# A change to a kernel

A Trainium2 kernel in raw Bass. Each change is traced through the code before it is run; then its result is given, and at the end why.

## The inputs

From the reference program:

~~~python
kernel_name = 'mk_flamingo_gated_d1_seqx_r8_94e512'
~~~

The reference program's inputs, by name, type and shape:

~~~text
x: float32 [16, 128, 128]
ctx_768: float32 [16, 120, 96]
g_xattn: float32 [1]
g_ffn: float32 [1]
L0_xattn_ln1_g: float32 [128]
L0_xattn_ln1_b: float32 [128]
L0_xattn_ln2_g: float32 [96]
L0_xattn_ln2_b: float32 [96]
L0_xattn_Wq: float32 [128, 128]
L0_xattn_bq: float32 [128]
L0_xattn_Wk: float32 [96, 128]
L0_xattn_bk: float32 [128]
L0_xattn_Wv: float32 [96, 128]
L0_xattn_bv: float32 [128]
L0_xattn_Wo: float32 [128, 128]
L0_xattn_bo: float32 [128]
L0_ffn_wqkv: float32 [2, 128, 1536]
L0_ffn_q_scale: float32 [2, 64]
L0_ffn_k_scale: float32 [2, 64]
L0_ffn_wo: float32 [2, 512, 128]
L0_ffn_ln_g: float32 [2, 128]
L0_ffn_ln_b: float32 [2, 128]
L0_ffn_w1: float32 [2, 128, 682]
L0_ffn_b1: float32 [2, 682]
L0_ffn_w2: float32 [2, 341, 128]
L0_ffn_b2: float32 [2, 128]
~~~

## The kernel

This version passes the check below. Parts that the changes do not touch are left out, as marked.

~~~python
from contextlib import ExitStack
import numpy as np
import concourse.bass as bass
from concourse import mybir
F32 = mybir.dt.float32
F32R = mybir.dt.float32r
ALU = mybir.AluOpType
ACT = mybir.ActivationFunctionType
AX = mybir.AxisListType
B, N, D = 16, 128, 128
NC, DC = 120, 96
HEADS, DH, W = 8, 64, 64
INNER = HEADS * DH
PAIRS = HEADS // 2
DEPTH = 2
HID = int(D * 4 * 2 / 3)
CH = [(0, 128), (128, 128), (256, HID - 256)]
GB = 4
NG = B // GB
# ... lines 20 to 44 left out
def build(nc, x, ctx_768, g_xattn, g_ffn, ln1_g, ln1_b, ln2_g, ln2_b, Wq, bq, Wk, bk, Wv, bv, Wo, bo,
          wqkv, q_scale, k_scale, wo, ln_g, ln_b, w1, b1, w2, b2, rot, mask, ident, out):
    ctx = ExitStack()
    with ctx:
        def sb(name, shape, dt=F32):
            return ctx.enter_context(nc.sbuf_tensor(name, shape, dt))
        def sem(name):
            return ctx.enter_context(nc.semaphore(name))
        def sem2(name):
            return [sem(name + "0"), sem(name + "1")]
        def sb2(name, shape, dt=F32):
            return [sb(name + "0", shape, dt), sb(name + "1", shape, dt)]
        shared = sb("shared", [128, 6 * 2 * INNER])
        class Carve:
            def __init__(self):
                self.at = 0
# ... lines 61 to 65 left out
                return v.rearrange("p (a b) -> p a b", a=shape[0]) if len(shape) == 2 else v
        idn = sb("idn", [128, 128])
# ... lines 68 to 73 stand in the diff
        eps2t = sb("eps2t", [128, 1])
        wq_s, wo_s = sb("wq_s", [D, D]), sb("wo_s", [D, D])
        wk_s, wv_s = sb("wk_s", [DC, D]), sb("wv_s", [DC, D])
        cols = sb("cols", [128, 8])
        bvb, bob = sb("bvb", [128, D]), sb("bob", [128, D])
# ... lines 79 to 82 left out
        wqkv_lo = sb("wqkv_lo", [D, DEPTH * 3 * INNER], F32R)
        wo_raw = sb("wo_raw", [128, DEPTH, PAIRS, D])
        w1_raw = sb("w1_raw", [D, DEPTH, 2 * HID])
        w2_raw = sb("w2_raw", [128, DEPTH, 3, D])
        lgb = sb("lgb", [128, 3, DEPTH])
        b1_raw = sb("b1_raw", [128, DEPTH, 6])
        b1_all = sb("b1_all", [128, DEPTH, 6])
# ... lines 90 to 105 stand in the diff
        lnv, lnc, r1, rc = (sb(n, [128, GB]) for n in ("lnv", "lnc", "r1", "rc"))
        bst2, mv2 = sb("bst2", [128, GB, 6]), sb("mv2", [128, GB, 2])
        lnv2, r2 = sb("lnv2", [128, GB]), sb("r2", [128, GB])
        cut = Carve()
        zx, zc = cut(N, GB, D), cut(NC, GB, DC)
        x1T, c1T = cut(D, GB * N), cut(DC, GB, NC)
        xqT, xkT, xv = cut(D, GB, N), cut(D, GB, NC), cut(NC, GB, D)
# ... lines 113 to 121 left out
        cut = Carve()
# ... lines 123 to 125 left out
        qT, kT = sb2("qT", [128, PAIRS, N]), sb2("kT", [128, PAIRS, N])
        vv = sb2("vv", [N, INNER])
        sm1, sm0 = sb2("sm1", [128, PAIRS, 128]), sb2("sm0", [128, PAIRS, W])
        zo = sm1[1]
        nm = sb2("nm", [128, 8])
        p1, p0 = sb2("p1", [128, PAIRS, 128]), sb2("p0", [128, PAIRS, W])
        psum_ = sb2("psum_", [128, 8])
# ... lines 133 to 148 stand in the diff
                             "ld_cols", "ld_b", "ld_bg", "ld_wqkv"))
        cst_v = sem("cst_v")
        cst_g = sem("cst_g")
        tanh_done = sem("tanh_done")
        tab_done = sem("tab_done")
        wsplit = sem("wsplit")
        b1_ps, b1_done = sem("b1_ps"), sem("b1_done")
        xbias = sem("xbias")
        x_st, x_rs, x_z, x_zT, x_1T, x_c1T = (sem(n) for n in ("x_st", "x_rs", "x_z", "x_zT", "x_1T", "x_c1T"))
        x_q_ps, x_k_ps, x_v_ps, x_q, x_k, x_v = (sem(n) for n in ("x_q_ps", "x_k_ps", "x_v_ps", "x_q", "x_k", "x_v"))
# ... lines 159 to 165 stand in the diff
        sq_done, ss_sum, ss_ready, ln_done, r_ready = (sem2(n) for n in ("sq_done", "ss_sum", "ss_ready", "ln_done", "r_ready"))
        qn_ready, v_ready, c_ready, s_ready, rot_ready = (sem2(n) for n in ("qn_ready", "v_ready", "c_ready", "s_ready", "rot_ready"))
        rT_ps, qT_ready, kT_ready = (sem2(n) for n in ("rT_ps", "qT_ready", "kT_ready"))
# ... lines 169 to 199 stand in the diff
                both(g, True)
            both(NG - 2, False)
            last(NG - 1)
        def apart(carrier, s, value, k):
            if carrier is nc.gpsimd:
                carrier.wait_ge(s, value)
                carrier.tensor_tensor(mark_g[:], ones[:, 0:1], ones[:, 1:2], ALU.mult)
# ... lines 207 to 209 left out
        def h_of(b):
            return xs[:, bass.ds(b, 1), 0:N].rearrange("p o n -> p (o n)")
# ... lines 212 to 214 left out
        def _(sp):
# ... lines 216 to 218 left out
            sp.dma_start(idn[:], ident).then_inc(ld_st, 16)
            sp.dma_start(wq_s[:], Wq).then_inc(ld_st, 16)
            sp.dma_start(wo_s[:], Wo).then_inc(ld_st, 16)
# ... lines 222 to 225 left out
            sp.dma_start(wo_raw[:], wo.rearrange("l (c p) n -> p l c n", p=128)).then_inc(ld_w, 16)
# ... lines 227 to 238 left out
        def _(pool):
# ... lines 240 to 249 left out
            T, C = nc.gpsimd.tensor_tensor, nc.gpsimd.tensor_copy
# ... lines 251 to 278 left out
            def step(at, on):
                if on(2):
                    m = at(2)
                    j = m.j
                    pool.wait_ge(s_ready[j], 4 * m.g + 4)
                    for s in range(2):
                        part = slice(s * INNER, (s + 1) * INNER)
                        pool.wait_ge(c_ready[j], 2 * m.g + s + 1)
                        T(qr[j][:, part], rc1[j][:, part], rs1[j][:, part], ALU.add).then_inc(rot_ready[j], 1)
                if on(1):
                    m = at(1)
                    j = m.j
                    pool.wait_ge(ri_ready[j], m.g + 1)
                    nc.gpsimd.tensor_tensor(p1[j][:], p1[j][:], pri[j][:, 0:4].unsqueeze(2).to_broadcast([128, PAIRS, 128]),
                                            ALU.mult).then_inc(pn_ready[j], 1)
                    nc.gpsimd.tensor_tensor(p0[j][:], p0[j][:], pri[j][:, 4:8].unsqueeze(2).to_broadcast([128, PAIRS, W]),
                                            ALU.mult).then_inc(pn_ready[j], 1)
                if on(3):
                    m = at(3)
                    j, q4 = m.j, qn[m.j][:].rearrange("p (s h u d) -> p s h u d", s=2, h=HEADS, u=2)
                    s4 = rs1[j][:].rearrange("p (s h u d) -> p s h u d", s=2, h=HEADS, u=2)
                    apart(nc.gpsimd, qn_ready[j], m.g + 1, 0)
                    for s in range(2):
                        for u in range(2):
# ... lines 303 to 326 stand in the diff
            pe.wait_ge(ld_c0, 16 * 3)
            pe.wait_ge(ld_st, 16 * 3)
            def qkv(m, part):
                done = (qk_ps, qk_ps, v_ps)[part]
                whi = wqkv_hi[:, bass.ds(m.layer * 3 * INNER + part * INNER, INNER)]
                wlo = wqkv_lo[:, bass.ds(m.layer * 3 * INNER + part * INNER, INNER)]
                j = m.j
                mm(ps[:, part, :], h_hi[j][:], whi, start=True, stop=False)
# ... lines 335 to 341 stand in the diff
            def tokens_T(g):
                pe.wait_ge(x_z, 2 * GB * g + GB)
                for i in range(GB):
                    last = tr(ps[:, 0, i * 128:i * 128 + 128], zx[:, i, :], idn[:])
# ... lines 346 to 351 left out
            def q_in(g):
                pe.wait_ge(x_1T, g + 1)
                mm(ps[:, 2, :], wq_s[:], x1T[:], start=True, stop=True).then_inc(x_q_ps, 1)
            def k_in(g):
                pe.wait_ge(x_c1T, g + 1)
                mm(ps[:, 3, 0:GB * NC], wk_s[:], c1T[:].rearrange("p b n -> p (b n)"), start=True, stop=True).then_inc(x_k_ps, 1)
# ... lines 358 to 388 left out
            def first(g):
# ... lines 390 to 406 left out
            def last_group(g):
                probs_T(g)
                pe.wait_ge(wsplit, 2)
                first_qk(0)
                mix(g)
# ... lines 412 to 417 stand in the diff
                            k = l * 6 + s * 3 + c
                            last = mm(ps[0:m, 3, k:k + 1], w1_raw[:, l, s * HID + o:s * HID + o + m], lgb[:, 1, l:l + 1],
# ... lines 420 to 434 stand in the diff
                if on(0):
                    m = at(0)
# ... lines 437 to 439 left out
                        pe.wait_ge(kT_ready[at(1).j], at(1).g + 1)
                    pe.wait_ge(pn_ready[j], 2 * m.g + 2)
# ... lines 442 to 449 stand in the diff
                    last.then_inc(pt_ps[j], 1)
                if on(1):
                    m = at(1)
                    j = m.j
                    if not on(0):
                        pe.wait_ge(qT_ready[j], m.g + 1)
                        pe.wait_ge(kT_ready[j], m.g + 1)
                        mm(ps[:, TQ, 0:2], idn[:], idn[:, 0:2], start=True, stop=True)
                    for c in range(PAIRS):
                        for a in (0, 64):
# ... lines 460 to 465 stand in the diff
                                      start=True, stop=True)
                    last.then_inc(s_ps[j], 1)
# ... lines 468 to 474 left out
                if on(-1):
# ... lines 476 to 494 stand in the diff
                    qkv(at(2), 2)
# ... lines 496 to 516 left out
                if on(-1):
                    m = at(-1)
                    j = m.j
                    pe.wait_ge(d2_ready[j], m.g + 1)
                    mm(ps[:, S0, VAR], ones[:], dsq[j][:], start=True, stop=True).then_inc(var_ps[j], 1)
                if on(2):
# ... lines 523 to 525 left out
                    for c in range(PAIRS):
                        last = tr(ps[:, TQ, c * 128:(c + 1) * 128], qr[j][:, c * 128:(c + 1) * 128], idn[:])
                    last.then_inc(rT_ps[j], 1)
                    pe.wait_ge(rot_ready[j], 2 * m.g + 2)
                    for c in range(PAIRS):
# ... lines 531 to 555 stand in the diff
                if g >= 2:
                    pe.wait_ge(ot_ready[j], g // 2)
                for i in range(GB):
                    last = tr(ps[:, j, i * 128:(i + 1) * 128], stg[j][:, i, :], idn[:])
# ... lines 560 to 587 stand in the diff
        def _(act):
            A = nc.scalar.activation
            for k, (v, n) in enumerate(((ln1_g, D), (ln1_b, D), (ln2_g, DC), (ln2_b, DC), (bq, D), (bk, D))):
                act.dma_start(cols[0:n, k:k + 1], v.rearrange("(p o) -> p o", o=1)).then_inc(ld_cols, 16)
            act.wait_ge(ld_gate, 16 * 2)
            A(tg[:], gates[:], ACT.Tanh).then_inc(tanh_done, 1)
            nc.scalar.preload_act_table_set("natural_log_exp_and_others")
            act.wait_ge(cst_v, 5)
            def squares(m, s):
                act.wait_ge(qk_ps[m.j], 2 * m.g + s + 1)
                A(sqr[m.j][:, s * INNER:(s + 1) * INNER], ps[:, s, :], ACT.Square).then_inc(sq_done[m.j], 1)
            def norms_ln(m):
                act.wait_ge(ss_ready[m.j], m.g + 1)
                A(lns[m.j][:], ssc[m.j][:], ACT.Ln, scale=LN_SCALE).then_inc(ln_done[m.j], 1)
            def norms_exp(m):
                act.wait_ge(ln_done[m.j], m.g + 1)
                A(rr[m.j][:], lns[m.j][:], ACT.Exp, scale=-0.5, bias=backt[:]).then_inc(r_ready[m.j], 1)
            def norms(g):
                act.wait_ge(x_st, 16 * g + 16)
                A(lnv[:], mv[:, :, 1], ACT.Ln, bias=eps2t[:], scale=1.0 + EPS).then_inc(x_rs, 1)
                A(lnc[0:NC, :], cmv[0:NC, :, 1], ACT.Ln, bias=epst[0:NC, :]).then_inc(x_rs, 1)
                act.wait_ge(x_rs, 4 * g + 2)
                A(r1[:], lnv[:], ACT.Exp, scale=-0.5).then_inc(x_rs, 1)
                A(rc[0:NC, :], lnc[0:NC, :], ACT.Exp, scale=-0.5).then_inc(x_rs, 1)
# ... lines 612 to 635 left out
            def context_affine(g):
                act.wait_ge(x_zT, 2 * g + 2)
                A(c1T[:].rearrange("p b n -> p (b n)"), ps[0:DC, 1, 0:GB * NC], ACT.Identity, scale=cols[0:DC, 2:3],
                  bias=cols[0:DC, 3:4]).then_inc(x_c1T, 1)
            def k_out(g):
                act.wait_ge(x_k_ps, g + 1)
                A(xkT[:].rearrange("p b n -> p (b n)"), ps[:, 3, 0:GB * NC], ACT.Identity, bias=cols[:, 5:6]).then_inc(x_k, 1)
            def first(g):
# ... lines 644 to 651 left out
                A(wqkv_hi[:], wqkv_raw[:].rearrange("p l n -> p (l n)"), ACT.Copy).then_inc(wsplit, 1)
            def both(g, more):
# ... lines 654 to 661 left out
                exps(g + 1)
# ... lines 663 to 673 stand in the diff
                if on(-2):
                    m = at(-2)
                    j = m.j
                    act.wait_ge(var_ps[j], m.g + 1)
                    A(lnl[j][:], ps[:, S0, VAR], ACT.Ln, bias=epst[:]).then_inc(lnl_done[j], 1)
                if on(1):
# ... lines 680 to 682 left out
                    A(vv[j][:], ps[:, VB, :], ACT.Copy).then_inc(v_ready[j], 1)
                if on(-2):
                    m = at(-2)
                    j = m.j
                    act.wait_ge(lnl_done[j], m.g + 1)
                    A(rstd[j][:], lnl[j][:], ACT.Exp, scale=-0.5).then_inc(rstd_ready[j], 1)
                if on(0):
# ... lines 690 to 692 left out
                    A(pT1[j][:].rearrange("p c n -> p (c n)"), ps[:, TQ, :], ACT.Copy).then_inc(pt_ready[j], 1)
                    act.wait_ge(pt_ps[j], 2 * m.g + 2)
                    for u in range(2):
                        A(pT0[j][:, u, :, :].rearrange("p c n -> p (c n)"), ps[u * W:(u + 1) * W, TK, 0:256],
                          ACT.Copy).then_inc(pt_ready[j], 1)
                if on(1):
                    m = at(1)
                    j = m.j
                    for c in range(PAIRS):
                        act.wait_ge(sm_ready[j], 8 * m.g + c + 1)
                        A(p1[j][:, c, :], sm1[j][:, c, :], ACT.Exp, bias=nm[j][:, c:c + 1], scale=-1.0,
                          accum_out=psum_[j][:, c:c + 1]).then_inc(p_done[j], 1)
                if on(3):
# ... lines 706 to 711 stand in the diff
                    for c in range(PAIRS):
                        act.wait_ge(sm_ready[j], 8 * m.g + 4 + c + 1)
                        A(p0[j][:, c, :], sm0[j][:, c, :], ACT.Exp, bias=nm[j][:, 4 + c:5 + c], scale=-1.0,
                          accum_out=psum_[j][:, 4 + c:5 + c]).then_inc(p_done[j], 1)
                if on(0):
# ... lines 717 to 719 left out
                    A(oT[j][:].rearrange("p c n -> p (c n)"), ps[:, OB, :], ACT.Copy).then_inc(oT_ready[j], 1)
# ... lines 721 to 724 left out
                if on(2):
# ... lines 726 to 728 left out
                    A(qT[j][:].rearrange("p c n -> p (c n)"), ps[:, TQ, :], ACT.Copy).then_inc(qT_ready[j], 1)
                    act.wait_ge(rT_ps[j], 2 * m.g + 2)
                    A(kT[j][:].rearrange("p c n -> p (c n)"), ps[:, TK, :], ACT.Copy).then_inc(kT_ready[j], 1)
            def unshifted(g):
# ... lines 733 to 736 left out
                act.wait_ge(f_upd, 2 * NG * (DEPTH - 1) + 2 * g + 3)
                A(stg[j][0:64, :, :], lo, ACT.Copy).then_inc(st_ready[j], 1)
                act.wait_ge(f_upd, 2 * NG * (DEPTH - 1) + 2 * g + 4)
                A(stg[j][64:128, :, :], hi, ACT.Copy).then_inc(st_ready[j], 1)
            for layer in range(DEPTH):
                pipeline(act, layer, step, before={-1: lambda: results(NG - 1)} if layer == 0 else {})
                nc.scalar.preload_act_table_set("gelu_and_others")
# ... lines 744 to 777 stand in the diff
                    norms_exp(m)
            for g in range(1, NG):
                unshifted(g)
        @block.vector
        def _(dve):
            V = nc.vector
            V.memset(ones[:], 1.0 / D).then_inc(cst_v, 1)
            V.memset(epst[:], EPS).then_inc(cst_v, 1)
            V.memset(mark_v[:, 7:8], 0.0).then_inc(f_upd, 2)
# ... lines 787 to 792 stand in the diff
                j = m.j
                V.tensor_copy(h_hi[j][:], h_of(m.b)).then_inc(h_hi_ok[j], 1)
                dve.wait_ge(h_hi_ok[j], m.g + 1)
                V.tensor_tensor(h_lo[j][:], h_of(m.b), h_hi[j][:].bitcast(F32), ALU.subtract).then_inc(h_ready[j], 1)
            def squared_norms(m):
                dve.wait_ge(sq_done[m.j], 2 * m.g + 2)
                V.tensor_reduce(ss[m.j][:], sqr[m.j][:].rearrange("p (h d) -> p h d", d=DH), AX.X, ALU.add).then_inc(ss_sum[m.j], 1)
                dve.wait_ge(ss_sum[m.j], m.g + 1)
                V.tensor_scalar(ssc[m.j][:], ss[m.j][:], 1e-24, None, ALU.max).then_inc(ss_ready[m.j], 1)
            def over_norms(m):
                dve.wait_ge(r_ready[m.j], m.g + 1)
                V.tensor_tensor(qn[m.j].rearrange("p (h d) -> p h d", d=DH), ps[:, QB:KB + 1, :].rearrange("p s (h d) -> p (s h) d", d=DH),
                                rr[m.j][:].unsqueeze(2).to_broadcast([128, 2 * HEADS, DH]), ALU.mult).then_inc(qn_ready[m.j], 1)
# ... lines 806 to 852 left out
            def stack_in(g):
                dve.wait_ge(x_st2, 2 * GB * g + 2 * GB)
                dve.wait_ge(x_rs2, 2 * g + 2)
                for i in range(GB):
                    V.tensor_scalar(zo[:, i, :], row(xt, g * GB + i), mv2[:, i, 0:1], r2[:, i:i + 1],
                                    ALU.subtract, ALU.mult).then_inc(x_z2, 1)
            def first(g):
# ... lines 860 to 872 left out
            def both(g, more):
# ... lines 874 to 879 left out
                v_out(g + 1)
# ... lines 881 to 890 stand in the diff
                over_norms(m)
                stack_in(g)
            groups(dve, first, both, last_group)
            dve.wait_ge(ld_b1, 16 * 12)
            dve.wait_ge(b1_ps, 1)
            for c, (o, m) in enumerate(CH):
                V.tensor_tensor(b1_all[0:m, :, c::3], ps[0:m, 3, 0:12].rearrange("p (l s c) -> p l s c", l=2, s=2)[:, :, :, c],
                                b1_raw[0:m, :, c::3], ALU.add).then_inc(b1_done, 1)
            def cosine(m, s):
                part = slice(s * INNER, (s + 1) * INNER)
                V.tensor_tensor(rc1[m.j][:, part].rearrange("p (h d) -> p h d", h=HEADS),
# ... lines 902 to 912 stand in the diff
                    j = m.j
                    dve.wait_ge(y_ps[j], m.g + 1)
# ... lines 915 to 920 stand in the diff
                if on(2):
# ... lines 922 to 924 left out
                if on(1):
# ... lines 926 to 928 left out
                    for c in range(PAIRS):
                        V.tensor_tensor_reduce(out=sm1[j][:, c, :], in0=ps[:, S1, c * 128:(c + 1) * 128], in1=msk[:, 0:128],
                                               scale=-1.0, scalar=3e38, op0=ALU.add, op1=ALU.min,
                                               accum_out=nm[j][:, c:c + 1]).then_inc(sm_ready[j], 1)
                    apart(V, s_ps[j], 2 * m.g + 2, 1)
                    for c in range(PAIRS):
                        V.tensor_tensor_reduce(out=sm0[j][:, c, :], in0=ps[:, S0, c * W:(c + 1) * W], in1=msk[:, 128:192],
                                               scale=-1.0, scalar=3e38, op0=ALU.add, op1=ALU.min,
                                               accum_out=nm[j][:, 4 + c:5 + c]).then_inc(sm_ready[j], 1)
# ... lines 938 to 955 stand in the diff
                    w1_in(at(2).layer)
                if on(1):
                    m = at(1)
# ... lines 959 to 973 stand in the diff
            dve.wait_ge(tab_done, 6)
            def result(g):
                j = g % 2
                dve.wait_ge(st_T[j], g // 2 + 1)
                V.scalar_tensor_tensor(out=ot[g][:].rearrange("p b n -> p (b n)"), in0=ps[:, j, :], scalar=tg[:, 1:2],
                                       in1=xt[:, g * GB:(g + 1) * GB, :].rearrange("p b n -> p (b n)"),
                                       op0=ALU.mult, op1=ALU.add).then_inc(ot_ready[j], 1)
            for layer in range(DEPTH):
                pipeline(dve, layer, step, before={0: lambda: dve.wait_ge(x_out, 2 * NG)})
# ... lines 983 to 1028 stand in the diff
    "ln1_g", "ln1_b", "ln2_g", "ln2_b", "Wq", "bq", "Wk", "bk", "Wv", "bv", "Wo", "bo")] + ["L0_ffn_" + n for n in (
    "wqkv", "q_scale", "k_scale", "wo", "ln_g", "ln_b", "w1", "b1", "w2", "b2")]
# ... lines 1031 to 1044 left out
~~~

## The check

Each version is built for the chip and then run in the instruction-level simulator with its race detector on. The run must end, and the outputs must be finite and agree with the reference within bounds. A version can fail by a data race, a semaphore race, a deadlock, NaN or inf, wrong values, a read of memory that it has not written, or a refusal by the build. The simulator fills memory that was never written with NaN and refuses most reads of bytes that still belong to an earlier tile.

## Change 1, to the kernel above

~~~diff
--- before.py
+++ after.py
@@ -68,6 +68,7 @@
         msk = sb("msk", [128, 192])
         rott = sb("rott", [128, 4, DH])
         ones = sb("ones", [128, 128])
+        cen = sb("cen", [128, 128])
         epst = sb("epst", [128, 1])
         mark_v, mark_g = sb("mark_v", [128, 8]), sb("mark_g", [128, 1])
         backt = sb("backt", [128, 1])
@@ -90,16 +91,11 @@
         qks = sb("qks", [128, DEPTH, 2, DH])
         ctab = sb("ctab", [128, DEPTH, 2, DH])
         stab = sb("stab", [128, DEPTH, 2, DH])
-        wo_l = sb("wo_l", [128, PAIRS, D])
-        w1g = sb("w1g", [D, 2 * HID])
-        w1_hi, w1_lo = sb("w1_hi", [D, 2 * HID], F32R), sb("w1_lo", [D, 2 * HID], F32R)
-        w2_hi, w2_lo = sb("w2_hi", [128, 3, D], F32R), sb("w2_lo", [128, 3, D], F32R)
-        b1_l, b2_l = sb("b1_l", [128, 6]), sb("b2_l", [128, 1])
+        w1g = sb("w1g", [D, DEPTH, 2 * HID])
         xt = sb("xt", [N, B, D])
         ct = sb("ct", [NC, B, DC])
         xs = sb("xs", [D, B, N + 1])
-        hn_hi = sb("hn_hi", [D, B, N], F32R)
-        hn_lo = sb("hn_lo", [D, B, N], F32R)
+        hn = sb("hn", [D, B, N])
         bst = sb("bst", [128, GB, 6])
         cst = sb("cst", [128, GB, 6])
         mv, cmv = sb("mv", [128, GB, 2]), sb("cmv", [128, GB, 2])
@@ -133,16 +129,16 @@
         pri = sb2("pri", [128, 8])
         pT1, pT0 = sb2("pT1", [128, PAIRS, 128]), sb2("pT0", [W, 2, 2, 128])
         oT = sb2("oT", [128, PAIRS, N])
-        dd, dsq, lnl, rstd, hnf = (sb2(n, [D, N]) for n in ("dd", "dsq", "lnl", "rstd", "hnf"))
+        dsq, lnl, rstd = (sb2(n, [D, N]) for n in ("dsq", "lnl", "rstd"))
         cut = Carve()
-        gl, uu = cut(128, 3, 512), cut(128, 3, 512)
-        u_hi, u_lo = sb("u_hi", [128, 3, 512], F32R), sb("u_lo", [128, 3, 512], F32R)
+        gl = cut(128, 3, 512)
+        uu = [sb(f"uu{k}", [128, 3, 512]) for k in range(2)]
         stg = [cut(D, GB, N) for _ in range(2)]
         ot = [cut(N, GB, D) for _ in range(NG)]
         ps = ctx.enter_context(nc.psum_tensor("ps", [128, 8, 512], F32))
         QB, KB, VB, TQ, TK, S1, S0, OB = range(8)
-        FB, FB_LAST = 6, 7
-        MEAN, VAR = slice(PAIRS * W, PAIRS * W + N), slice(PAIRS * W + N, PAIRS * W + 2 * N)
+        FB = 6
+        DEV, VAR = slice(PAIRS * W, PAIRS * W + N), slice(PAIRS * W + N, PAIRS * W + 2 * N)
         block = ctx.enter_context(nc.Block())
         ld_x0, ld_c0, ld_x1, ld_x, ld_c, ld_w, ld_small, ld_b1, ld_st, ld_gate, ld_cols, ld_b, ld_bg, ld_wqkv = (
             sem(n) for n in ("ld_x0", "ld_c0", "ld_x1", "ld_x", "ld_c", "ld_w", "ld_small", "ld_b1", "ld_st", "ld_gate",
@@ -159,7 +155,6 @@
         x_s, x_nm, x_p, x_ri, x_pT_ps, x_pT, x_c_ps, x_c, x_y_ps = (
             sem(n) for n in ("x_s", "x_nm", "x_p", "x_ri", "x_pT_ps", "x_pT", "x_c_ps", "x_c", "x_y_ps"))
         x_res, x_st2, x_rs2, x_z2, x_T2, x_out = (sem(n) for n in ("x_res", "x_st2", "x_rs2", "x_z2", "x_T2", "x_out"))
-        layer_w = sem("layer_w")
         layer_w1 = sem("layer_w1")
         h_ready, qk_ps, v_ps = (sem2(n) for n in ("h_ready", "qk_ps", "v_ps"))
         h_hi_ok = sem2("h_hi_ok")
@@ -169,31 +164,24 @@
         s_ps, sm_ready, p_done = (sem2(n) for n in ("s_ps", "sm_ready", "p_done"))
         ri_ready, pn_ready, pt_ps, pt_ready = (sem2(n) for n in ("ri_ready", "pn_ready", "pt_ps", "pt_ready"))
         o_ps, oT_ready, y_ps, x_upd = (sem2(n) for n in ("o_ps", "oT_ready", "y_ps", "x_upd"))
-        m_ps, d_ready, d2_ready, var_ps, lnl_done, rstd_ready, hnf_ready, hh_ready, hn_ready = (
-            sem2(n) for n in ("m_ps", "d_ready", "d2_ready", "var_ps", "lnl_done", "rstd_ready", "hnf_ready", "hh_ready", "hn_ready"))
-        g_ps, gl_ready, u_ready, uh_ready, ul_ready, f_acc = (
-            [sem(f"{n}{c}") for c in range(3)] for n in ("g_ps", "gl_ready", "u_ready", "uh_ready", "ul_ready", "f_acc"))
+        m_ps, d2_ready, var_ps, lnl_done, rstd_ready, hn_ready = (
+            sem2(n) for n in ("m_ps", "d2_ready", "var_ps", "lnl_done", "rstd_ready", "hn_ready"))
+        cen_ok = sem("cen_ok")
+        g_ps, gl_ready, u_ready, f_acc = (
+            [sem(f"{n}{c}") for c in range(3)] for n in ("g_ps", "gl_ready", "u_ready", "f_acc"))
         f_ps, f_upd = sem("f_ps"), sem("f_upd")
         st_ready, st_T, ot_ready = (sem2(n) for n in ("st_ready", "st_T", "ot_ready"))
         stored = sem("stored")
         class Batch:
-            def __init__(self, layer, pair, n):
+            def __init__(self, layer, n):
                 self.layer = layer
                 self.j = n % 2
-                self.g = layer * (B // 2) + pair + n // 2
-                self.b = (pair + n // 2) * 2 + self.j
+                self.g = layer * (B // 2) + n // 2
+                self.b = n
         def pipeline(eng, layer, step, first=-2, before={}):
-            def alone(n):
-                step(lambda d: Batch(layer, 0, n + d), lambda d: 0 <= n + d < B)
-            for n in range(first, 2):
+            for n in range(first, B + 2):
                 before.get(n, lambda: None)()
-                alone(n)
-            with eng.Fori(0, (B - 6) // 2) as pair:
-                for n in (2, 3):
-                    step(lambda d, n=n: Batch(layer, pair, n + d), lambda d: True)
-            for n in range(B - 4, B + 2):
-                before.get(n, lambda: None)()
-                alone(n)
+                step(lambda d: Batch(layer, n + d), lambda d: 0 <= n + d < B)
         def groups(eng, first, both, last):
             first(0)
             with eng.Fori(0, NG - 2) as g:
@@ -303,24 +291,7 @@
                             tb = stab[:, bass.ds(m.layer, 1), s, u * 32:u * 32 + 32].to_broadcast([128, HEADS, 32])
                             nc.gpsimd.tensor_tensor(s4[:, s, :, u, :], q4[:, s, :, 1 - u, :], tb, ALU.mult).then_inc(s_ready[j], 1)
             for layer in range(DEPTH):
-                def of(t):
-                    return t[:, bass.ds(layer, 1)]
-                C(wo_l[:], wo_raw[:, layer]).then_inc(layer_w, 1)
                 pipeline(pool, layer, step, -3)
-                pool.wait_ge(b1_done, 3)
-                w2_parts = [(o, n, m, w2_raw[0:m, bass.ds(layer, 1), o:o + n, :].rearrange("p o c n -> p (o c) n"))
-                            for o, n, m in ((0, 2, 128), (2, 1, CH[2][1]))]
-                for o, n, m, raw in w2_parts:
-                    C(w2_hi[0:m, o:o + n, :], raw).then_inc(layer_w, 1)
-                for c, (o, m) in enumerate(CH):
-                    C(b1_l[0:m, c::3], b1_all[0:m, bass.ds(layer, 1), c::3].rearrange("p o n -> p (o n)")).then_inc(layer_w, 1)
-                C(b2_l[:], lgb[:, 2, bass.ds(layer, 1)]).then_inc(layer_w, 1)
-                pool.wait_ge(layer_w, 9 * layer + 7)
-                for o, n, m, raw in w2_parts:
-                    T(w2_lo[0:m, o:o + n, :], raw, w2_hi[0:m, o:o + n, :].bitcast(F32), ALU.subtract).then_inc(layer_w, 1)
-                with pool.Fori(1, NG) as g:
-                    pool.wait_ge(uh_ready[0], layer * NG + g + 1)
-                    T(u_lo[:, 0, :], uu[:, 0, :], u_hi[:, 0, :].bitcast(F32), ALU.subtract).then_inc(ul_ready[0], 1)
         @block.tensor
         def _(pe):
             mm, tr = nc.tensor.matmul, nc.tensor.transpose
@@ -335,7 +306,7 @@
                 mm(ps[:, part, :], h_hi[j][:], wlo, start=False, stop=False)
                 mm(ps[:, part, :], h_lo[j][:], whi, start=False, stop=True).then_inc(done[j], 1)
             def first_qk(layer):
-                m = Batch(layer, 0, 0)
+                m = Batch(layer, 0)
                 pe.wait_ge(h_ready[m.j], m.g + 1)
                 qkv(m, 0)
                 qkv(m, 1)
@@ -412,6 +383,7 @@
                 project(g)
                 pe.wait_ge(ld_w, 16 * 5)
                 pe.wait_ge(ld_b, 16 * 6)
+                pe.wait_ge(cen_ok, 1)
                 for l in range(DEPTH):
                     for s in range(2):
                         for c, (o, m) in enumerate(CH):
@@ -420,15 +392,12 @@
                                       start=True, stop=True)
                 last.then_inc(b1_ps, 1)
             groups(pe, first, both, last_group)
-            def hidden(g, c, halves_=(0, 1)):
+            def hidden(layer, g, c, halves_=(0, 1)):
                 o, m = CH[c]
-                hh = hn_hi[:, bass.ds(g * GB, GB), :].rearrange("p b n -> p (b n)")
-                hl = hn_lo[:, bass.ds(g * GB, GB), :].rearrange("p b n -> p (b n)")
+                hg = hn[:, g * GB:(g + 1) * GB, :].rearrange("p b n -> p (b n)")
                 for s in halves_:
                     o2 = s * HID + o
-                    mm(ps[0:m, 2 * c + s, :], w1_hi[:, o2:o2 + m], hh, start=True, stop=False)
-                    mm(ps[0:m, 2 * c + s, :], w1_hi[:, o2:o2 + m], hl, start=False, stop=False)
-                    last = mm(ps[0:m, 2 * c + s, :], w1_lo[:, o2:o2 + m], hh, start=False, stop=True)
+                    last = mm(ps[0:m, 2 * c + s, :], w1g[:, layer, o2:o2 + m], hg, start=True, stop=True)
                 if 1 in halves_:
                     last.then_inc(g_ps[c], 1)
             def step(at, on):
@@ -442,8 +411,6 @@
                     for c in range(PAIRS):
                         last = tr(ps[:, TQ, c * 128:(c + 1) * 128], p1[j][:, c, :], idn[:])
                     last.then_inc(pt_ps[j], 1)
-                    if on(-2):
-                        pe.wait_ge(lnl_done[at(-2).j], at(-2).g + 1)
                     for c in range(2):
                         last = tr(ps[:, TK, c * 128:(c + 1) * 128],
                                   p0[j][:, 2 * c:2 * c + 2, :].rearrange("p a k -> p (a k)"), idn[:])
@@ -460,6 +427,8 @@
                             last = mm(ps[a:a + 64, S1, c * 128:(c + 1) * 128], qT[j][a:a + 64, c, W:N], kT[j][a:a + 64, c, :],
                                       start=True, stop=True)
                     last.then_inc(s_ps[j], 1)
+                    if on(-2):
+                        pe.wait_ge(hn_ready[at(-2).j], at(-2).g + 1)
                     for c in range(PAIRS):
                         for a in (0, 64):
                             last = mm(ps[a:a + 64, S0, c * W:(c + 1) * W], qT[j][a:a + 64, c, 0:W], kT[j][a:a + 64, c, 0:W],
@@ -476,19 +445,20 @@
                     m = at(-1)
                     j = m.j
                     pe.wait_ge(x_upd[j], 2 * m.g + 2)
-                    if on(-2) and not on(0):
+                    if on(1):
+                        pe.wait_ge(sm_ready[at(1).j], 8 * at(1).g + 8)
+                    elif on(-2):
                         pm = at(-2)
                         pe.wait_ge(lnl_done[pm.j], pm.g + 1)
-                    if on(1):
-                        pe.wait_ge(sm_ready[at(1).j], 8 * at(1).g + 8)
-                    mm(ps[:, S0, MEAN], ones[:], h_of(m.b), start=True, stop=True).then_inc(m_ps[j], 1)
+                        pe.wait_ge(hn_ready[pm.j], pm.g + 1)
+                    mm(ps[:, S0, DEV], cen[:], h_of(m.b), start=True, stop=True).then_inc(m_ps[j], 1)
                 if on(1) and not on(2):
-                    pe.wait_ge(layer_w1, 3 * at(1).layer + 3)
-                    hidden(0, 0)
+                    pe.wait_ge(layer_w1, at(1).layer + 1)
+                    hidden(at(1).layer, 0, 0)
                 if on(0) and not on(1):
-                    hidden(0, 1, [0])
+                    hidden(at(0).layer, 0, 1, [0])
                 if on(-1) and not on(0):
-                    hidden(0, 2, [0])
+                    hidden(at(-1).layer, 0, 2, [0])
                 if on(2):
                     if on(1):
                         pe.wait_ge(v_ready[at(1).j], at(1).g + 1)
@@ -531,25 +501,22 @@
                         last = tr(ps[:, TK, c * 128:(c + 1) * 128], qr[j][:, INNER + c * 128:INNER + (c + 1) * 128], idn[:])
                     last.then_inc(rT_ps[j], 1)
                 if on(0) and not on(1):
-                    hidden(0, 1, [1])
+                    hidden(at(0).layer, 0, 1, [1])
                 if on(0):
                     m = at(0)
                     j = m.j
-                    if not on(-1):
-                        pe.wait_ge(layer_w, 9 * m.layer + 1)
                     pe.wait_ge(oT_ready[j], m.g + 1)
                     for c in range(PAIRS):
-                        last = mm(ps[:, OB, 0:N], wo_l[:, c, :], oT[j][:, c, :], start=(c == 0), stop=(c == PAIRS - 1))
+                        last = mm(ps[:, OB, 0:N], wo_raw[:, m.layer, c, :], oT[j][:, c, :], start=(c == 0), stop=(c == PAIRS - 1))
                     last.then_inc(y_ps[j], 1)
-            def back(gl_, c, bank):
+            def back(gl_, c):
                 o, m = CH[c]
-                pe.wait_ge(ul_ready[c], gl_ + 1)
-                if c == 0 and bank == FB:
-                    pe.wait_ge(f_upd, 2 * gl_ + 2)
-                mm(ps[:, bank, :], w2_hi[0:m, c, :], u_hi[0:m, c, :], start=(c == 0), stop=False)
-                mm(ps[:, bank, :], w2_hi[0:m, c, :], u_lo[0:m, c, :], start=False, stop=False)
-                last = mm(ps[:, bank, :], w2_lo[0:m, c, :], u_hi[0:m, c, :], start=False, stop=(c == 2))
-                last.then_inc(f_acc[c], 1)
+                layer, bank = gl_ // NG, FB + gl_ % 2
+                pe.wait_ge(u_ready[c], gl_ + 1)
+                if c == 0 and gl_ % NG >= 2:
+                    pe.wait_ge(f_upd, 2 * (gl_ - 2) + 4)
+                mm(ps[:, bank, :], w2_raw[0:m, layer, c, :], uu[gl_ % 2][0:m, c, :],
+                   start=(c == 0), stop=(c == 2)).then_inc(f_acc[c], 1)
             def final_T(g):
                 j = g % 2
                 pe.wait_ge(st_ready[j], 2 * (g // 2) + 2)
@@ -560,28 +527,22 @@
                 last.then_inc(st_T[j], 1)
             for layer in range(DEPTH):
                 pipeline(pe, layer, step, before={-1: lambda: out_T(NG - 1)} if layer == 0 else {})
-                hidden(0, 2, [1])
-                pe.wait_ge(layer_w, 9 * layer + 9)
-                with pe.Fori(0, NG - 1) as g:
+                hidden(layer, 0, 2, [1])
+                pe.wait_ge(hn_ready[1], (B // 2) * (layer + 1))
+                for g in range(NG - 1):
                     gl_ = layer * NG + g
-                    pe.wait_ge(hn_ready[1], (B // 2) * (layer + 1))
-                    pe.wait_ge(u_ready[0], gl_ + 1)
-                    hidden(g + 1, 0)
-                    back(gl_, 0, FB)
-                    back(gl_, 1, FB)
-                    pe.wait_ge(u_ready[1], gl_ + 1)
-                    hidden(g + 1, 1)
-                    back(gl_, 2, FB)
-                    pe.wait_ge(u_ready[2], gl_ + 1)
-                    hidden(g + 1, 2)
+                    for c in range(3):
+                        pe.wait_ge(u_ready[c], gl_ + 1)
+                        hidden(layer, g + 1, c)
+                        back(gl_, c)
                 gl_ = layer * NG + NG - 1
-                back(gl_, 0, FB_LAST)
-                back(gl_, 1, FB_LAST)
+                back(gl_, 0)
+                back(gl_, 1)
                 if layer + 1 < DEPTH:
                     first_qk(layer + 1)
                 else:
                     final_T(0)
-                back(gl_, 2, FB_LAST)
+                back(gl_, 2)
             for g in range(1, NG):
                 final_T(g)
         @block.scalar
@@ -663,11 +624,11 @@
                 results(g)
             def last_group(g):
                 probs_T(g)
-                squares(Batch(0, 0, 0), 0)
-                squares(Batch(0, 0, 0), 1)
+                squares(Batch(0, 0), 0)
+                squares(Batch(0, 0), 1)
                 mixed(g)
-                norms_ln(Batch(0, 0, 0))
-                norms_exp(Batch(0, 0, 0))
+                norms_ln(Batch(0, 0))
+                norms_exp(Batch(0, 0))
                 norm_out(g)
             groups(act, first, both, last_group)
             def step(at, on):
@@ -706,6 +667,11 @@
                     squares(at(3), 0)
                 if on(3):
                     squares(at(3), 1)
+                if on(-1):
+                    m = at(-1)
+                    j = m.j
+                    act.wait_ge(m_ps[j], m.g + 1)
+                    A(dsq[j][:], ps[:, S0, DEV], ACT.Square).then_inc(d2_ready[j], 1)
                 if on(1):
                     m = at(1)
                     j = m.j
@@ -744,34 +710,17 @@
                 def chunk(gl_, c):
                     o, m = CH[c]
                     act.wait_ge(g_ps[c], gl_ + 1)
-                    A(gl[0:m, c, :], ps[0:m, 2 * c + 1, :], ACT.Gelu, bias=b1_l[0:m, 3 + c:4 + c]).then_inc(gl_ready[c], 1)
-                def split(gl_, c):
-                    o, m = CH[c]
-                    act.wait_ge(u_ready[c], gl_ + 1)
-                    A(u_hi[0:m, c, :], uu[0:m, c, :], ACT.Copy).then_inc(uh_ready[c], 1)
-                act.wait_ge(layer_w, 9 * layer + 9)
-                chunk(layer * NG, 0)
-                chunk(layer * NG, 1)
-                split(layer * NG, 0)
-                split(layer * NG, 1)
-                with act.Fori(0, NG - 1) as g:
-                    gl_ = layer * NG + g
-                    chunk(gl_, 2)
-                    chunk(gl_ + 1, 0)
-                    split(gl_, 2)
-                    act.wait_ge(f_acc[0], gl_ + 1)
-                    split(gl_ + 1, 0)
-                    chunk(gl_ + 1, 1)
-                    split(gl_ + 1, 1)
-                gl_ = layer * NG + NG - 1
-                chunk(gl_, 2)
+                    A(gl[0:m, c, :], ps[0:m, 2 * c + 1, :], ACT.Gelu, bias=b1_all[0:m, gl_ // NG, 3 + c:4 + c]).then_inc(gl_ready[c], 1)
+                act.wait_ge(b1_done, 3)
+                for g in range(NG):
+                    for c in range(3):
+                        chunk(layer * NG + g, c)
                 if layer + 1 == DEPTH:
                     unshifted(0)
                 else:
                     nc.scalar.preload_act_table_set("natural_log_exp_and_others")
-                split(gl_, 2)
                 if layer + 1 < DEPTH:
-                    m = Batch(layer + 1, 0, 0)
+                    m = Batch(layer + 1, 0)
                     squares(m, 0)
                     squares(m, 1)
                     norms_ln(m)
@@ -787,6 +736,9 @@
             V.memset(backt[:], LN_BACK).then_inc(cst_v, 1)
             V.memset(xs[64:128, :, 0:1], 0.0).then_inc(cst_v, 1)
             V.memset(eps2t[:], EPS * EPS).then_inc(cst_v, 1)
+            dve.wait_ge(ld_st, 16 * 3)
+            dve.wait_ge(cst_v, 5)
+            V.tensor_tensor(cen[:], idn[:], ones[:], ALU.subtract).then_inc(cen_ok, 1)
             def row(t, b):
                 return t[:, bass.ds(b, 1), :].rearrange("p o d -> p (o d)")
             def head_in(m):
@@ -881,10 +833,10 @@
                 maxima(g + 1)
                 stack_in(g)
             def last_group(g):
-                m = Batch(0, 0, 0)
+                m = Batch(0, 0)
                 dve.wait_ge(x_out, 2)
                 head_in(m)
-                head_in(Batch(0, 0, 1))
+                head_in(Batch(0, 1))
                 sums(g)
                 squared_norms(m)
                 residual(g)
@@ -902,11 +854,7 @@
                                 qn[m.j][:, part].rearrange("p (h d) -> p h d", h=HEADS),
                                 ctab[:, bass.ds(m.layer, 1), s, :].to_broadcast([128, HEADS, DH]), ALU.mult).then_inc(c_ready[m.j], 1)
             def w1_in(layer):
-                V.tensor_scalar(w1g[:], w1_raw[:, layer, :], lgb[:, 0, layer:layer + 1], None, ALU.mult).then_inc(layer_w1, 1)
-                dve.wait_ge(layer_w1, 3 * layer + 1)
-                V.tensor_copy(w1_hi[:], w1g[:]).then_inc(layer_w1, 1)
-                dve.wait_ge(layer_w1, 3 * layer + 2)
-                V.tensor_tensor(w1_lo[:], w1g[:], w1_hi[:].bitcast(F32), ALU.subtract).then_inc(layer_w1, 1)
+                V.tensor_scalar(w1g[:, layer, :], w1_raw[:, layer, :], lgb[:, 0, layer:layer + 1], None, ALU.mult).then_inc(layer_w1, 1)
             def step(at, on):
                 if on(-1):
                     m = at(-1)
@@ -915,6 +863,12 @@
                     for t, q in zip(halves(xs, m.b, 1), (0, 64)):
                         t = t.rearrange("p o n -> p (o n)")
                         V.tensor_tensor(t, ps[q:q + 64, OB, 0:N], t, ALU.add).then_inc(x_upd[j], 1)
+                if on(-2):
+                    m = at(-2)
+                    j = m.j
+                    dve.wait_ge(rstd_ready[j], m.g + 1)
+                    V.tensor_tensor(hn[:, bass.ds(m.b, 1), :].rearrange("p o n -> p (o n)"), ps[:, S0, DEV], rstd[j][:],
+                                    ALU.mult).then_inc(hn_ready[j], 1)
                 if on(3) and on(1):
                     dve.wait_ge(v_ps[at(1).j], at(1).g + 1)
                     head_in(at(3))
@@ -938,18 +892,6 @@
                 if on(2):
                     m = at(2)
                     cosine(m, 1)
-                if on(-2):
-                    m = at(-2)
-                    j = m.j
-                    dve.wait_ge(rstd_ready[j], m.g + 1)
-                    V.tensor_tensor(hnf[j][:], dd[j][:], rstd[j][:], ALU.mult).then_inc(hnf_ready[j], 1)
-                if on(-1):
-                    m = at(-1)
-                    j = m.j
-                    dve.wait_ge(m_ps[j], m.g + 1)
-                    V.tensor_tensor(dd[j][:], h_of(m.b), ps[:, S0, MEAN], ALU.subtract).then_inc(d_ready[j], 1)
-                    dve.wait_ge(d_ready[j], m.g + 1)
-                    V.tensor_tensor(dsq[j][:], dd[j][:], dd[j][:], ALU.mult).then_inc(d2_ready[j], 1)
                 if on(3):
                     squared_norms(at(3))
                 elif on(2):
@@ -959,15 +901,6 @@
                     j = m.j
                     dve.wait_ge(p_done[j], 8 * m.g + 8)
                     V.reciprocal(pri[j][:], psum_[j][:]).then_inc(ri_ready[j], 1)
-                if on(-2):
-                    m = at(-2)
-                    j = m.j
-                    hh = hn_hi[:, bass.ds(m.b, 1), :].rearrange("p o n -> p (o n)")
-                    hl = hn_lo[:, bass.ds(m.b, 1), :].rearrange("p o n -> p (o n)")
-                    dve.wait_ge(hnf_ready[j], m.g + 1)
-                    V.tensor_copy(hh, hnf[j][:]).then_inc(hh_ready[j], 1)
-                    dve.wait_ge(hh_ready[j], m.g + 1)
-                    V.tensor_tensor(hl, hnf[j][:], hh.bitcast(F32), ALU.subtract).then_inc(hn_ready[j], 1)
                 if on(3):
                     over_norms(at(3))
             dve.wait_ge(ld_small, 16 * 4)
@@ -983,46 +916,32 @@
                 def gate(gl_, c):
                     o, m = CH[c]
                     dve.wait_ge(gl_ready[c], gl_ + 1)
-                    V.scalar_tensor_tensor(out=uu[0:m, c, :], in0=ps[0:m, 2 * c, :], scalar=b1_l[0:m, c:c + 1], in1=gl[0:m, c, :],
-                                           op0=ALU.add, op1=ALU.mult).then_inc(u_ready[c], 1)
-                def low(gl_, c):
-                    o, m = CH[c]
-                    dve.wait_ge(uh_ready[c], gl_ + 1)
-                    V.tensor_tensor(u_lo[0:m, c, :], uu[0:m, c, :], u_hi[0:m, c, :].bitcast(F32), ALU.subtract).then_inc(ul_ready[c], 1)
-                def update(g, gl_, bank=FB):
+                    if gl_ >= 2:
+                        dve.wait_ge(f_acc[c], gl_ - 1)
+                    V.scalar_tensor_tensor(out=uu[gl_ % 2][0:m, c, :], in0=ps[0:m, 2 * c, :], scalar=b1_all[0:m, gl_ // NG, c:c + 1],
+                                           in1=gl[0:m, c, :], op0=ALU.add, op1=ALU.mult).then_inc(u_ready[c], 1)
+                def update(g, gl_):
                     dve.wait_ge(f_acc[2], gl_ + 1)
                     for t, q in zip(halves(xs, g * GB, GB), (0, 64)):
-                        V.scalar_tensor_tensor(out=t, in0=ps[q:q + 64, bank, :].rearrange("p (b n) -> p b n", b=GB),
-                                               scalar=b2_l[q:q + 64, :], in1=t, op0=ALU.add, op1=ALU.add).then_inc(f_upd, 1)
-                dve.wait_ge(layer_w, 9 * layer + 9)
-                gate(layer * NG, 0)
-                gate(layer * NG, 1)
-                low(layer * NG, 0)
-                low(layer * NG, 1)
-                with dve.Fori(0, NG - 1) as g:
-                    gl_ = layer * NG + g
-                    gate(gl_, 2)
-                    dve.wait_ge(ul_ready[0], gl_ + 1)
-                    gate(gl_ + 1, 0)
-                    low(gl_, 2)
-                    gate(gl_ + 1, 1)
-                    update(g, gl_)
-                    low(gl_ + 1, 1)
-                gl_ = layer * NG + NG - 1
+                        V.scalar_tensor_tensor(out=t, in0=ps[q:q + 64, FB + gl_ % 2, :].rearrange("p (b n) -> p b n", b=GB),
+                                               scalar=lgb[q:q + 64, 2, gl_ // NG:gl_ // NG + 1], in1=t, op0=ALU.add, op1=ALU.add).then_inc(f_upd, 1)
+                dve.wait_ge(b1_done, 3)
+                for g in range(NG):
+                    for c in range(3):
+                        gate(layer * NG + g, c)
+                    if g > 0:
+                        update(g - 1, layer * NG + g - 1)
                 if layer + 1 < DEPTH:
                     dve.wait_ge(f_upd, 2 * NG * layer + 4)
-                    head_in(Batch(layer + 1, 0, 0))
-                gate(gl_, 2)
-                if layer + 1 < DEPTH:
-                    head_in(Batch(layer + 1, 0, 1))
-                low(gl_, 2)
-                if layer + 1 == DEPTH:
+                    head_in(Batch(layer + 1, 0))
+                    head_in(Batch(layer + 1, 1))
+                else:
                     result(0)
-                update(NG - 1, gl_, FB_LAST)
+                update(NG - 1, layer * NG + NG - 1)
                 dve.wait_ge(f_upd, 2 * NG * layer + 2 * NG + 2)
                 if layer + 1 < DEPTH:
-                    squared_norms(Batch(layer + 1, 0, 0))
-                    over_norms(Batch(layer + 1, 0, 0))
+                    squared_norms(Batch(layer + 1, 0))
+                    over_norms(Batch(layer + 1, 0))
             for g in range(1, NG):
                 result(g)
 _INS = ["x", "ctx_768", "g_xattn", "g_ffn"] + ["L0_xattn_" + n for n in (
~~~

### Trace

1. Hunks in order.
- Adds `cen`. Removes `wo_l`, the `w1_hi/lo`, `w2_hi/lo`, `b1_l`, `b2_l` and `hn_hi/lo` tiles. `w1g` gains a layer dim, and `hn` is one fp32 tile.
- Removes `dd`, `hnf`, `u_hi`, `u_lo`. `uu` becomes two own tiles, so `stg`/`ot` move down in the carve. FB=6; MEAN is renamed DEV.
- Semaphores: `layer_w`, `d_ready`, `hnf_ready`, `hh_ready`, `uh_ready`, `ul_ready` go; `cen_ok` comes.
- `Batch`/`pipeline` are fully unrolled.
- Pool loses its copies and the u_lo loop.
- PE: fp32 `hidden`, DEV matmul with `cen`, new `hn_ready` waits on bank 6, `back` alternating banks 6/7, unrolled group loop.
- ACT: Square from PSUM into `dsq`; plain chunk loop.
- DVE: makes `cen`; `hn` = DEV*rstd, moved early in the step; new gate/update loop.

2. `cen`. `cst_v` gets one increment each from ones, epst, backt, xs, eps2t: 5, equal to the wait. `ld_st` has three printed DMAs (idn, wq_s, wo_s) and the same wait of 48 that PE uses. `idn - 1/D` is symmetric, so `cen.T @ h` is h minus the mean over partitions. PE waits `cen_ok` in `last_group`, before any DEV matmul.

3. Unrolling. The old g was layer*8 + pair + n//2, with b = 2(pair + n//2)+j. The new values are layer*8+n//2 and b=n. For n=7: g=3, j=1, b=7, the same values. Python ints into `bass.ds` were already used by `Batch(0, 0, 0)`.

4. Bank 6 (S0: columns 0..255, DEV 256..383, VAR 384..511) carries accesses from three engines. Can any two meet? Take step n=5.
- ACT Ln reads VAR(3) after `var_ps`, then Exp raises `rstd_ready`.
- DVE reads DEV(3) only after `rstd_ready`, hence after Ln.
- PE writes S0 scores of batch 6 after `hn_ready` of batch 3. DVE reads them into sm0.
- PE then waits `sm_ready` 8*g+8 before writing DEV(4).
- ACT Square reads it after `m_ps`, and PE writes VAR(4) after `d2_ready`.
The bank is handed from engine to engine with a wait each time.

5. Edges of the same chain. n=1: `on(-2)` is false and nothing is pending. n=15: `on(1)` is false, so the `elif` waits `lnl_done` and `hn_ready` of 13. n=16: it waits for 14. n=17: Ln and the hn product of 15 only. The removed `lnl_done` wait before the TK transposes is thereby replaced before each bank-6 write. A `start=True` clears only bits, and no accumulation is open in that bank.

6. Does the new ACT Square make a cycle? It waits `m_ps`(n-1), which needs `x_upd` and `sm_ready`, both from DVE work needing `y_ps`(n-1) from PE step n-1 and `s_ps`. `s_ps` needs `hn_ready`(n-2), which needs Exp early in ACT step n, whose inputs `var_ps`(n-2) and `v_ps`(n+1) PE issues in step n-1. Before Square, ACT runs squares(at(3)), needing `qk_ps`. PE's issue of it is in left-out lines, and no printed PE line from the VAR wait on issues it, so it stands earlier. The p0 exponentials after Square hold up nothing PE needs before DEV. No printed cycle exists.

7. Reuse of `dsq`, `rstd`. ACT rewrites `dsq[j]` two batches later, having waited `var_ps` of the earlier batch. `rstd[j]` for n-2 is written after `var_ps`(n-2); PE had by then waited `hn_ready`(n-3), which DVE raises after its read of batch n-4. That is ordered through PE.

8. `hn` before `hidden(layer, 0, 0)` at n=14: batches 0..3 are read, and PE has waited `hn_ready` through batch 12. Later groups follow `hn_ready[1]` >= 8*(layer+1), reached by batch 15. `layer_w1` reaches layer+1 from the one instruction in `w1_in`, at n=13.

9. FFN, layer 0. g=0: PE waits `u_ready[0]`>=1, writes group 1 into banks 0,1 (read by both ACT and DVE, since gate waits `gl_ready`), then back(0,0) into bank 6, after DEV(15) was read. g=1 uses bank 7; the OB reads precede `hn_ready`. g=2: bank 6 again, wait `f_upd` >= 4. The counter starts at 2 from the mark memset and update(0) makes it 4. g=3: wait 6, from update(1).

10. `uu` reuse: gate(2,c) waits `f_acc[c]` >= 1, which back(0,c) raises. gate(4,c) in layer 1 waits 3, already met. `gl` reuse: chunk(gl+1,c) needs `g_ps[c]`, raised after PE waited `u_ready[c]` gl+1, so the gate has read it.

11. Could DVE and PE wait on each other? DVE runs gates of g, then update(g-1), needing back(g-1,2), which PE issues after only `u_ready` of g-1. PE's g>=2 wait wants update(g-2), placed before the gates of g. No cycle.

12. Layer end. `head_in` of batches 0,1 follows `f_upd` 4 (update(0)) and all gates, so `first_qk` into banks 0,1 via `h_ready` comes after their readers. ACT `squares` into storage possibly aliased with `gl` waits `qk_ps`, after the same gates. `squared_norms` waits `f_upd` 10 = 2+2*4. Bank 6/7 writes in layer 1 depend on `qn_ready`, behind that wait. In layer 1, `final_T(0)` needs `st_ready` from `unshifted(0)` with `f_upd` 11 and 12, met by update of gl=4; bank 0's gate reader was waited for by back(7,0). `result(0)` then releases nothing that back(7,2) needs.

13. Weights. `wo_raw`, `w1_raw`, `w2_raw` are covered on PE by `ld_w` 80. `lgb` column 2 in DVE's update is covered through `ld_b` on PE, then `b1_ps`. `b1_all` is guarded by `b1_done` 3 on both ACT and DVE. Is w2 row range legal? `0:m` with m=85 for c=2 matches `uu[0:m]`. Both operands are fp32.

14. Removed waits: with `layer_w` go Pool's tiles and all their readers. The carve now holds 1536+1024+2048=4608 of 6144 columns. `stg`, `ot` are written only after the pipeline consumers. SBUF shrinks by well over 10 KiB per partition. Scalars start on the same partition as their data (`q:q+64`).

15. Numerics: plain fp32 products replace three-term splits; variance is mean of squared deviations with the same EPS bias. Nothing loosens.

16. Forecast: no fault is found. The riskiest new access is DVE reading DEV in bank 6 between ACT's Ln and PE's next scores, closed by `dve.wait_ge(rstd_ready[j], m.g + 1)` and `pe.wait_ge(hn_ready[at(-2).j], at(-2).g + 1)`. The remaining risk lies in left-out PE lines. A pass is expected.

Verdict before the run: it passes the check (chance of passing: 86 in 100).

### Result

The version passed the check.

## Why change 1 passed

A near version failed with a data race:

~~~text
RaceCondition: Single-core race (core 0)
READ(wo_l) without proper synchronization with prior op WRITE(wo_l) which is Pool instruction #189, but this READ is only synchronized with Pool instructions through #182.
Prior Instruction I-271 :  PL TensorCopy out=[dt.float32@wo_l_set:[[512, 128], [1, 512]]] in=[dt.float32@wo_raw_set+512:[[1024, 128], [1, 512]]]  update:S[layer_w]++1
Current Instruction I-1207 :  PE Matmult wait:S[oT_ready0]>=8 out=[dt.float32@ps_set+3584:[[4096, 128], [1, 128]]] in=[dt.float32@oT0_set:[[512, 128], [1, 128]], dt.float32@wo_l_set:[[512, 128], [1, 128]]] start_tensor_calc=True stop_tensor_calc=False tile_size=(128, 128) tile_position=(0, 0) 
~~~

From that version to this one (the hunks that bear on the fault; 16 others are left out):

~~~diff
--- before.py
+++ after.py
@@ -92,7 +92,5 @@
         ctab = sb("ctab", [128, DEPTH, 2, DH])
         stab = sb("stab", [128, DEPTH, 2, DH])
-        wo_l = sb("wo_l", [128, PAIRS, D])
-        w1g = sb("w1g", [D, 2 * HID])
-        b1_l, b2_l = sb("b1_l", [128, 6]), sb("b2_l", [128, 1])
+        w1g = sb("w1g", [D, DEPTH, 2 * HID])
         xt = sb("xt", [N, B, D])
         ct = sb("ct", [NC, B, DC])
@@ -158,5 +156,4 @@
             sem(n) for n in ("x_s", "x_nm", "x_p", "x_ri", "x_pT_ps", "x_pT", "x_c_ps", "x_c", "x_y_ps"))
         x_res, x_st2, x_rs2, x_z2, x_T2, x_out = (sem(n) for n in ("x_res", "x_st2", "x_rs2", "x_z2", "x_T2", "x_out"))
-        layer_w = sem("layer_w")
         layer_w1 = sem("layer_w1")
         h_ready, qk_ps, v_ps = (sem2(n) for n in ("h_ready", "qk_ps", "v_ps"))
@@ -303,12 +292,5 @@
                             nc.gpsimd.tensor_tensor(s4[:, s, :, u, :], q4[:, s, :, 1 - u, :], tb, ALU.mult).then_inc(s_ready[j], 1)
             for layer in range(DEPTH):
-                def of(t):
-                    return t[:, bass.ds(layer, 1)]
-                C(wo_l[:], wo_raw[:, layer]).then_inc(layer_w, 1)
                 pipeline(pool, layer, step, -3)
-                pool.wait_ge(b1_done, 3)
-                for c, (o, m) in enumerate(CH):
-                    C(b1_l[0:m, c::3], b1_all[0:m, bass.ds(layer, 1), c::3].rearrange("p o n -> p (o n)")).then_inc(layer_w, 1)
-                C(b2_l[:], lgb[:, 2, bass.ds(layer, 1)]).then_inc(layer_w, 1)
         @block.tensor
         def _(pe):
@@ -520,13 +502,11 @@
                     last.then_inc(rT_ps[j], 1)
                 if on(0) and not on(1):
-                    hidden(0, 1, [1])
+                    hidden(at(0).layer, 0, 1, [1])
                 if on(0):
                     m = at(0)
                     j = m.j
-                    if not on(-1):
-                        pe.wait_ge(layer_w, 5 * m.layer + 1)
                     pe.wait_ge(oT_ready[j], m.g + 1)
                     for c in range(PAIRS):
-                        last = mm(ps[:, OB, 0:N], wo_l[:, c, :], oT[j][:, c, :], start=(c == 0), stop=(c == PAIRS - 1))
+                        last = mm(ps[:, OB, 0:N], wo_raw[:, m.layer, c, :], oT[j][:, c, :], start=(c == 0), stop=(c == PAIRS - 1))
                     last.then_inc(y_ps[j], 1)
             def back(gl_, c):
~~~

The easiest place to break was the per-layer output weight. The near version kept one `wo_l` and let Pool refill it with `C(wo_l[:], wo_raw[:, layer])`. The message pairs that copy, whose input is `wo_raw_set+512` (PAIRS*D = 512, so layer 1), with a PE matmul into bank 7 that waits `S[oT_ready0]>=8`. That is g = 7, batch 14 of layer 0. PE still needed layer 0's weights.

Pool's last pipeline job of layer 0, the `pn_ready` multiply for batch 15, does not wait for that matmul. Only the `b1_l` and `b2_l` copies stand between it and the refill, and their `b1_done` was met long before. PE's `layer_w` wait orders only copy before read; nothing ordered layer 0's reads before the next copy.

In the original kernel Pool also ran `pool.wait_ge(uh_ready[0], layer * NG + g + 1)` for g = 1 to 3. Those increments follow `hidden` of later groups, which PE issues after all `wo_l` reads, so the refill was safe. Change 1 drops that loop too, but PE now reads `wo_raw[:, m.layer, c, :]`, which no printed compute instruction rewrites. `w1g` likewise has a slice per layer, and `b1_all` and `lgb` are read in place.

The rule, from the message and code: a buffer refilled per layer needs its refill ordered behind its last reader.

The trace in hindsight. Step 14 came closest to the deciding point: "With `layer_w` go Pool's tiles and all their readers". It did not list the dropped `uh_ready[0]` waits or say that they had held back the `wo_l` refill, so the near version's hazard was never stated. Recounts hold: carve 1536+1024+2048 = 4608; `f_upd` 4, 6, 10, 11 and 12; m = 341-256 = 85; net SBUF saving about 17.2 KiB. Step 6 rests on left-out PE lines for the `qk_ps` issue, step 13 on left-out loads behind `ld_w` and `ld_b`, step 2 on possible further `ld_st` loads. The pass settles these doubts for the simulator; a chip was not run.

To carry over. When a change removes a loop or split stage on an engine that also refills a per-layer buffer, check whether its waits were what kept the refill behind the last reader, or whether readers now use per-layer storage that is not rewritten.
